# A change to a kernel

A Trainium2 kernel in Tile for eight cores. Each change is traced through the code before it is run; then its result is given, and at the end why.

## The inputs

From the reference program:

~~~python
kernel_name = 'mk_adj_ffn_d1_adj_r2_8a59fe'
~~~

The reference program's inputs, by name, type and shape, before any split over the cores:

~~~text
x: bfloat16 [8, 2048, 128]
adj: bfloat16 [2048, 2048]
L0_gnn_W: bfloat16 [128, 128]
L0_ffn_router_w: bfloat16 [8, 128]
L0_ffn_w1: bfloat16 [8, 128, 128]
L0_ffn_b1: bfloat16 [8, 128]
L0_ffn_w2: bfloat16 [8, 128, 128]
L0_ffn_b2: bfloat16 [8, 128]
~~~

## The kernel

This version passes the check below.

~~~python
import concourse.bass as bass
import concourse.tile as tile
from concourse import mybir
from concourse.libnrt import ArmIdentity, get_fabric
from concourse.masks import make_identity
BF = mybir.dt.bfloat16
F32 = mybir.dt.float32
ALU = mybir.AluOpType
ACT = mybir.ActivationFunctionType
PSUM = bass.MemoryType.PSUM
DRAM = bass.MemoryType.DRAM
ET = mybir.EngineType
E = 8
SHIFT = 0.125
ORDER = (
    "agg P 0 0 0;agg P 0 1 0;agg P 0 1 1;agg P 1 0 0;agg P 1 1 1;agg P 1 0 1;agg P 0 0 1;agg P 1 1 0;"
    "agg P 3 1 0;agg P 3 0 0;agg P 2 1 0;agg P 2 1 1;agg P 2 0 0;agg P 3 0 1;agg P 4 0 0;agg P 2 0 1;"
    "agg P 4 1 1;agg P 4 0 1;agg P 5 0 0;agg P 6 0 1;agg P 6 1 1;agg P 6 0 0;agg P 7 0 0;agg P 7 0 1;"
    "agg P 5 0 1;agg P 7 1 0;agg P 5 1 1;relu D 0 0;w G 5;agg P 4 1 0;relu D 0 1;agg P 3 1 1;agg P 7 1 1;"
    "add D 0;agg P 5 1 0;agg P 6 1 0;bn D 0 0;agg P 0 2 0;bn D 0 1;agg P 1 2 1;relu A 1 0;tpx P 0;relu A 1 1;"
    "ag D 0;agg P 2 2 1;w G 6;agg P 4 2 1;x1T A 0;add D 1;agg P 5 2 1;pow G 0;agg P 0 2 1;bn D 1 1;lg P 0;"
    "agg P 5 2 0;bn D 1 0;tpx P 1;w G 7;enter G;rt D 0;agg P 6 2 1;agg P 6 3 0;x1T A 1;tok G 0 2;agg P 3 2 0;"
    "agg P 1 2 0;ag D 1;agg P 2 2 0;agg P 4 2 0;df D 0;pow G 1;lg P 1;tok D 0 1;agg P 7 2 1;tanh A 0;"
    "agg P 3 2 1;cm D 0;tok D 0 0;ctp P 0;agg P 7 2 0;tok G 0 3;tp P 0 0;tok D 1 0;cT A 0;tp P 0 2;agg P 6 2 0;"
    "rt D 1;cw S 0;agg P 1 3 1;tp P 0 1;tok G 1 1;relu A 2 0;agg P 7 3 1;tp P 0 3;agg P 5 3 1;relu A 2 1;"
    "df D 1;agg P 2 3 1;xt G 0;add D 2;tp P 1 0;tanh A 1;agg P 3 3 0;tokT A 0;cm D 1;agg P 7 3 0;bn D 2 1;"
    "ctp P 1;tpx P 2;bn D 2 0;cb S 0 0;h P 0 0 0;cT A 1;h P 0 0;cw S 1;ag D 2;agg P 3 3 1;cb S 0 1;h P 0 1 0;"
    "gelu A 0 0;x1T D 2;pow G 2;h P 0 1;cb S 0 2;tok D 1 3;lg P 2;tok D 1 2;tp P 1 1;agg P 0 3 0;cb S 0 3;"
    "gelu A 0 1;agg P 0 3 1;h P 0 2 0;tok D 2 1;tok G 2 2;rt D 2;h P 0 2;agg P 1 3 0;cb S 1 0;agg P 4 3 1;"
    "gelu A 0 2;agg P 5 3 0;cmul D 0 0;cb S 1 2;df G 2;agg P 2 3 0;agg P 6 3 1;cmul D 0 1;tp P 1 2;agg P 4 3 0;"
    "tanh A 2;tp P 1 3;h P 0 3 0;cmul G 0 2;cm D 2;relu A 3 0;h P 0 3;ctp P 2;y P 0 0;relu A 3 1;cT D 2;"
    "tokT A 1;add D 3;cw S 2;y P 0 1;tok D 2 3;cb S 1 3;gelu A 0 3;bn D 3 1;tpx P 3;cb S 1 1;og D 0 0;"
    "h P 1 0 0;tok G 2 0;h P 1 0;bn D 3 0;x1T A 3;h P 1 1 0;h P 1 1;ag D 3;gelu A 1 0;snd G 0 0;tp P 2 3;"
    "lg P 3;cb S 2 3;tp P 2 2;cmul D 0 3;tp P 2 1;y P 0 2;pow G 3;cb S 2 2;gelu A 1 1;cb S 2 0;cmul D 1 0;"
    "h P 1 2 0;tp P 2 0;cb S 2 1;h P 1 2;tok G 3 1;rt D 3;y P 0 3;tokT A 2;h P 1 3 0;gelu A 1 2;h P 1 3;"
    "og D 0 1;df G 3;y P 1 0;st S 0 0;cmul D 1 1;gelu A 1 3;snd G 0 1;tok D 3 3;h P 2 0 0;cmul D 1 2;xt G 1;"
    "h P 2 0;y P 1 1;tanh A 3;gelu A 2 0;cm D 3;cmul D 1 3;ctp P 3;y P 1 2;tok G 3 0;tok D 3 2;y P 1 3;cT A 3;"
    "cmul D 2 0;xt G 2;cw S 3;tp P 3 0;h P 2 1 0;og D 1;h P 2 1;st S 0 1;tp P 3 3;h P 2 2 0;gelu A 2 1;h P 2 2;"
    "snd G 1;y P 2 0;xt G 3;gelu A 2 2;tp P 3 1;cmul D 2 1;h P 2 3 0;cb S 3 0;h P 2 3;cb S 3 3;tp P 3 2;"
    "y P 2 1;gelu A 2 3;cb S 3 1;tokT D 3;cmul D 2 2;cb S 3 2;h P 3 0 0;h P 3 0;og D 2 0;h P 3 1 0;h P 3 1;"
    "gelu A 3 0;cmul D 2 3;snd G 2 0;y P 2 2;gelu A 3 1;y P 2 3;cmul D 3 0;st S 1;h P 3 2 0;h P 3 2;og D 2 1;"
    "h P 3 3 0;snd G 2 1;h P 3 3;gelu A 3 2;cmul D 3 1;y P 3 0;st S 2 0;gelu A 3 3;y P 3 1;cmul D 3 2;og D 3 0;"
    "y P 3 2;cmul D 3 3;snd G 3 0;st S 2 1;y P 3 3;og D 3 1;snd G 3 1;st S 3 0;st S 3 1"
)
HALVED = (0, 2, 3)
def input_shard_spec():
    return {"x": (None, ("core_a", "core_b", "hbm"), None)}
def kernel(tc, ins, outs):
    nc = tc.nc
    x, adj = ins["x"], ins["adj"]
    W, rw = ins["L0_gnn_W"], ins["L0_ffn_router_w"]
    w1, b1, w2, b2 = (ins["L0_ffn_" + k] for k in ("w1", "b1", "w2", "b2"))
    out = outs[0]
    sync, act, dve, pool, pe = nc.sync, nc.scalar, nc.vector, nc.gpsimd, nc.tensor
    cms = [
        tc.tile_pool(name="sb", bufs=1),
        tc.tile_pool(name="ps", bufs=1, space=PSUM),
        tc.tile_pool(name="dr", bufs=1, space=DRAM),
        tc.manual_schedule(),
    ]
    sb, ps, dr, _ = [c.__enter__() for c in cms]
    pcount = [0]
    def bank(b, shape, dt=F32):
        pcount[0] += 1
        return ps.tile(shape, dt, name=f"pb{b}_{pcount[0]}", offset=2048 * b)
    hcount = [0]
    def hps():
        hcount[0] += 1
        return bank(4 + 2 * (hcount[0] % 2), [128, 1024])
    xs = sb.tile([128, 8, 2, 128], BF, name="xs")
    arow = sb.tile([128, 2, 2048], BF, name="arow", tag="cb", bufs=4)
    acol = [sb.tile([128, 2, 2, 256], BF, name=f"acol{i}", tag="ge", bufs=16) for i in range(4)]
    w1r = sb.tile([128, E, 128], BF, name="w1r", tag="gc", bufs=8)
    w2r = sb.tile([128, E, 128], BF, name="w2r", tag="gc", bufs=8)
    Wr = sb.tile([128, 128], BF, name="Wr")
    rwr = sb.tile([8, 128], BF, name="rwr")
    b1r = sb.tile([1, E * 128], BF, name="b1r")
    b2x = sb.tile([128, 4, 128], BF, name="b2x")
    junk = sb.tile([128, 512], BF, name="junk")
    dve.memset(junk[:], 0.0)
    xv = x.rearrange("b (p h) f -> p b (h f)", h=2)
    av = adj.rearrange("(rq i jh) n -> i rq jh n", i=4, jh=4)
    sync.dma_start(out=xs[:].rearrange("p b h f -> p b (h f)"), in_=xv)
    pid_a = act.partition_id()
    sync.dma_start(out=Wr[:], in_=W[:, :])
    pid_s = sync.partition_id()
    rv = adj[bass.ds(pid_a * 256, 256), :].rearrange("(p h) m -> p (h m)", h=2)
    act.dma_start(out=arow[:].rearrange("p h m -> p (h m)"), in_=rv)
    for i in range(4):
        eng, pid = ((act, pid_a), (sync, pid_s))[i % 2]
        eng.dma_start(
            out=acol[i][:].rearrange("p j h n -> p (j h) n"), in_=av[i, :, :, bass.ds(pid * 256, 256)]
        )
    sync.dma_start(out=rwr[:], in_=rw[:, :])
    sync.dma_start(out=b1r[:], in_=b1.rearrange("(o e) h -> o (e h)", o=1))
    sync.dma_start(out=w1r[:], in_=w1.rearrange("e d h -> d e h"))
    sync.dma_start(out=w2r[:], in_=w2.rearrange("e h d -> h e d"))
    ident = sb.tile([128, 128], BF, name="ident")
    make_identity(nc, ident[:])
    cen = sb.tile([128, 128], BF, name="cen")
    dve.tensor_scalar(cen[:], ident[:], 1.0 / 128, None, ALU.subtract)
    ones = sb.tile([128, 1], BF, name="ones")
    dve.memset(ones[:], 1.0)
    brow = sb.tile([1, 128], BF, name="brow")
    dve.memset(brow[:], 1.0 / (128 * SHIFT))
    mhalf = sb.tile([128, 4], F32, name="mhalf")
    dve.memset(mhalf[:], -0.5)
    epsc = sb.tile([128, 1], F32, name="epsc")
    dve.memset(epsc[:], 1e-5)
    shiftc = sb.tile([128, 1], F32, name="shiftc")
    dve.memset(shiftc[:], SHIFT)
    tiny = sb.tile([128, 1], F32, name="tiny")
    dve.memset(tiny[:], 1e-30)
    scr = sb.tile([128, 1], F32, name="scr")
    act.activation(scr[:], epsc[:], ACT.Sqrt)
    pool.memset(b2x[:], 0.0)
    cmp_ = [sb.tile([128, 128], BF, name=f"cm{g}") for g in range(4)]
    for c_ in cmp_:
        pool.memset(c_[:], 0.0)
    def warm(n, b):
        jp = bank(b, [128, 512])
        for _ in range(n):
            pe.matmul(jp[:], lhsT=junk[:, 0:128], rhs=junk[:], start=True, stop=True)
    warm(8, 7)
    wps = bank(0, [128, 128])
    xT = sb.tile([128, 16, 128], BF, name="xT")
    xtps = []
    for half in range(2):
        xtp = bank(1 + half, [128, 8, 128], BF)
        for i in range(8):
            t = half * 8 + i
            pe.transpose(xtp[:, i, :], xs[:, t // 2, t % 2, :], ident[:])
        xtps.append(xtp)
    pe.matmul(wps[:], lhsT=cen[:], rhs=Wr[:], start=True, stop=True)
    Wc = sb.tile([128, 128], BF, name="Wc")
    st1 = sb.tile([128, 16, 6], F32, name="st1")
    def stats(lo, hi):
        for t in range(lo, hi):
            dve.bn_stats(st1[:, t, :], xs[:, t // 2, t % 2, :])
    stats(0, 7)
    act.copy(xT[:, 0:8, :], xtps[0][:])
    dve.tensor_copy(xT[:, 8:16, :], xtps[1][:])
    act.copy(Wc[:], wps[:])
    stats(7, 16)
    hps_, hwr = [], {}
    for qd in range(4):
        hp = bank(3 + qd, [128, 2, 2, 128])
        for i in range(4):
            pe.matmul(hp[:, i // 2, i % 2, :], lhsT=xT[:, qd * 4 + i, :], rhs=Wc[:], start=True, stop=True)
        hps_.append(hp)
        if qd >= 2:
            hwr[qd] = sb.tile([128, 2, 2, 128], BF, name=f"hwr{qd}")
            act.copy(hwr[qd][:], hp[:])
    v1 = sb.tile([128, 16], F32, name="v1")
    v2 = sb.tile([128, 16], F32, name="v2")
    dve.tensor_tensor(v1[:], st1[:, :, 1], st1[:, :, 4], ALU.subtract)
    dve.tensor_tensor(v2[:], st1[:, :, 2], st1[:, :, 5], ALU.add)
    dve.scalar_tensor_tensor(v1[:], v1[:], 32.0, v1[:], ALU.mult, ALU.mult)
    dve.tensor_tensor(v1[:], v1[:], v2[:], ALU.add)
    rstd1 = sb.tile([128, 16], F32, name="rstd1")
    act.activation(rstd1[:], v1[:], ACT.Sqrt, scale=1.0 / 128, bias=epsc[:, 0:1])
    dve.reciprocal(rstd1[:], rstd1[:])
    hw = [sb.tile([128, 2, 4, 128], BF, name=f"hw{i}") for i in range(2)]
    def scale(qd):
        eng, src = (dve, hps_[qd]) if qd < 2 else (pool, hwr[qd])
        eng.tensor_tensor(
            hw[qd // 2][:, :, 2 * (qd % 2) : 2 * (qd % 2) + 2, :].rearrange("p h b o -> p b h o"),
            src[:],
            rstd1[:, 4 * qd : 4 * qd + 4].rearrange("p (b h) -> p b h", h=2).unsqueeze(3).to_broadcast([128, 2, 2, 128]),
            ALU.mult,
        )
    for qd in (0, 2, 3):
        scale(qd)
    S = [sb.tile([128, 2, 2, 128], BF, name=f"S{j}") for j in range(8)]
    avw = arow[:].rearrange("p h (rq j k) -> p h j k rq", j=8, k=2)
    sps = {}
    def s_row(j):
        sps[j] = bank((7, 0, 1, 2, 5, 6, 0, 1)[j], [128, 2, 2, 128])
        for k in range(2):
            for h in range(2):
                pe.matmul(sps[j][:, k, h, :], lhsT=avw[:, h, j, k], rhs=ident[:], start=(k == 0 and h == 0), stop=False)
    def s_col(j):
        for k in range(2):
            pe.matmul(
                sps[j][:, k], lhsT=ident[:], rhs=acol[j // 2][:, j % 2, k, :].rearrange("p (c h) -> p h c", h=2),
                start=False, stop=k == 1,
            )
        if j in (3, 5, 7):
            dve.tensor_scalar(S[j][:], sps[j][:], 0.0, None, ALU.max)
        else:
            act.activation(S[j][:], sps[j][:], ACT.Relu)
    dps = bank(7, [128, 2])
    def s_sum(j):
        for k in range(2):
            for h in range(2):
                pe.matmul(
                    dps[:, h : h + 1], lhsT=S[j][:, k, h, :], rhs=ones[:],
                    start=(j == 0 and k == 0 and h == 0), stop=(j == 7 and k == 1 and h == 1),
                )
    for f, js in (
        (s_row, (0, 1, 2, 3)), (s_col, (0, 1)), (s_row, (4, 5)), (s_col, (2, 3)), (s_col, (4, 5)), (s_row, (6, 7)),
        (s_col, (6, 7)), (scale, (1,)), (s_sum, (0, 1, 2, 3, 4, 5)), (lambda n: warm(n, 3), (1,)), (s_sum, (6, 7)),
    ):
        for j in js:
            f(j)
    sqd = sb.tile([128, 2], F32, name="sqd")
    act.activation(sqd[:], dps[:], ACT.Sqrt, bias=tiny[:, 0:1])
    dis = sb.tile([128, 2], F32, name="dis")
    dve.reciprocal(dis[:], sqd[:])
    z = [sb.tile([128, 2, 4, 128], BF, name=f"z{i}") for i in range(2)]
    diag = sb.tile([128, 2, 128], BF, name="diag")
    ndis = sb.tile([128, 2], F32, name="ndis")
    negd = sb.tile([128, 2], F32, name="negd")
    for i in range(2):
        for h in range(2):
            dve.tensor_scalar(z[i][:, h], hw[i][:, h], dis[:, h : h + 1], None, ALU.mult)
        if i == 0:
            dve.scalar_tensor_tensor(negd[:], sqd[:], -1.0, sqd[:], ALU.mult, ALU.mult)
            for h in range(2):
                dve.tensor_scalar(diag[:, h, :], ident[:], negd[:, h : h + 1], None, ALU.mult)
    dve.tensor_scalar(ndis[:], dis[:], -1.0, None, ALU.mult)
    every = [[sb.tile([128, 2, 4, 128], BF, name=f"every{i}_{j}") for j in range(8)] for i in range(2)]
    acm = tc.collective(replica_groups=[list(range(8))], shared_outs=[e[:] for ee in every for e in ee], sems=8)
    ag = acm.__enter__()
    SEMS = [[0], [1], [2, 3], [4, 5], [6, 7], [8, 9, 10], [11, 12, 13], [14, 15]]
    due = [0] * 8
    def trigger(i):
        s_ = next(k for k, v in enumerate(SEMS) if i in v)
        due[s_] += ag.remote_dma_broadcast_einops(
            every[i // 8][i % 8][:], z[i // 8][i % 8 :: 8], remote_sem=ag.sems[s_], repeat="R p h b o -> S (R p) h b o"
        )
    def arrive(s_):
        ag.wait_inc(ag.sems[s_], due[s_], acquire=[every[i // 8][i % 8][:] for i in SEMS[s_]])
    nxt = 0
    for i in range(16):
        trigger(i)
        while nxt < 5 and SEMS[nxt][-1] <= i - 4:
            arrive(nxt)
            nxt += 1
    for t in range(4):
        sync.dma_start(out=b2x[t:32:4, t, :], in_=b2[:, :])
    w1c = sb.tile([128, E, 128], BF, name="w1c")
    w1p = bank(2, [128, 1024])
    for i in range(2):
        pe.matmul(w1p[:, 512 * i : 512 * i + 512], lhsT=cen[:], rhs=w1r[:, 4 * i : 4 * i + 4, :], start=True, stop=False)
        pe.matmul(w1p[:, 512 * i : 512 * i + 512], lhsT=brow[:], rhs=b1r[:, 512 * i : 512 * i + 512], start=False, stop=True)
    act.copy(w1c[:].rearrange("p e h -> p (e h)"), w1p[:])
    warm(1, 6)
    rwp = bank(7, [128, 8], BF)
    pe.transpose(rwp[:, 0:8], rwr[:], ident[0:8, 0:8])
    rwt = sb.tile([128, E], BF, name="rwt")
    dve.tensor_copy(rwt[:], rwp[:, 0:8])
    w2s = sb.tile([128, E, 128], BF, name="w2s")
    dve.tensor_scalar(w2s[:], w2r[:], 0.5, None, ALU.mult)
    dve.tensor_scalar(b2x[:], b2x[:], 0.5, None, ALU.mult)
    act.activation(scr[:], epsc[:], ACT.Gelu)
    acc = [bank(g, [128, 2, 2, 128]) for g in range(4)]
    for g in range(4):
        for h in range(2):
            pe.matmul(
                acc[g][:, h], lhsT=diag[:, h, :], rhs=z[g // 2][:, h, 2 * (g % 2) : 2 * (g % 2) + 2, :],
                start=h == 0, stop=False,
            )
    rwp2 = bank(6, [128, 8])
    pe.matmul(rwp2[:, 0:8], lhsT=cen[:], rhs=rwt[:], start=True, stop=True)
    rwc = sb.tile([128, E], BF, name="rwc")
    dve.tensor_copy(rwc[:], rwp2[:, 0:8])
    rec = [sb.tile([128, 8, 512], BF, name=f"rec{g}") for g in range(4)]
    T = {}
    def new(key, shape, dt=BF, **kw):
        T[key] = sb.tile(shape, dt, name=key.replace(" ", "_"), **kw)
        return T[key]
    def flat(ap):
        return ap.rearrange("p a b c -> p (a b) c")
    left = [16] * 4
    def agg(en, j, g, k):
        left[g] -= 1
        for h in range(2):
            pe.matmul(
                acc[g][:, h], lhsT=S[j][:, k, h, :], rhs=every[g // 2][j][:, k, 2 * (g % 2) : 2 * (g % 2) + 2, :],
                start=False, stop=(left[g] == 0 and h == 1),
            )
    def relu(en, g, h):
        r = T[f"r{g}"] if f"r{g}" in T else new(f"r{g}", [128, 2, 2, 128], tag="r", bufs=2)
        if en is act:
            act.activation(r[:, h], acc[g][:, h], ACT.Relu, scale=ndis[:, h : h + 1])
        else:
            dve.tensor_scalar(r[:, h], acc[g][:, h], ndis[:, h : h + 1], 0.0, ALU.mult, ALU.max)
    def add(en, g):
        x1 = new(f"x1{g}", [128, 4, 128])
        en.tensor_tensor(
            x1[:].rearrange("p (b h) c -> p b h c", h=2), T[f"r{g}"][:].rearrange("p h b c -> p b h c"),
            xs[:, 2 * g : 2 * g + 2], ALU.add,
        )
    def bn(en, g, k):
        st = T[f"st{g}"] if f"st{g}" in T else new(f"st{g}", [128, 4, 6], F32)
        for t in (2 * k, 2 * k + 1):
            dve.bn_stats(st[:, t, :], T[f"x1{g}"][:, t, :])
    def ag_(en, g):
        mv = new(f"mv{g}", [128, 4, 2], F32)
        for t in range(4):
            dve.bn_aggr(mv[:, t, :], T[f"st{g}"][:, t, :])
        dve.tensor_scalar(new(f"ve{g}", [128, 4], F32)[:], mv[:, :, 1], 1e-5, None, ALU.add)
    def pow_(en, g):
        pool.tensor_tensor(new(f"rs{g}", [128, 4], F32)[:], T[f"ve{g}"][:], mhalf[:], ALU.pow)
    def tok(en, g, t):
        tk = T[f"tok{g}"] if f"tok{g}" in T else new(f"tok{g}", [128, 4, 128])
        en.tensor_scalar(
            tk[:, t, :], T[f"x1{g}"][:, t, :], T[f"mv{g}"][:, t, 0:1], T[f"rs{g}"][:, t : t + 1], ALU.subtract, ALU.mult
        )
    def tp(en, g, t):
        pe.transpose(T[f"tp{g}"][:, t, :], T[f"tok{g}"][:, t, :], ident[:])
    def tokT(en, g):
        o_ = new(f"tokT{g}", [128, 4, 128])
        if en is act:
            act.activation(o_[:], T[f"tp{g}"], ACT.Identity, bias=shiftc[:, 0:1])
        else:
            dve.tensor_scalar(o_[:], T[f"tp{g}"], SHIFT, None, ALU.add)
    def tpx(en, g):
        bk = T[f"bk{g}"] = bank(g, [128, 1024], BF)
        T[f"tp{g}"] = bk[:, 0:512].rearrange("p (t c) -> p t c", t=4)
        T[f"px{g}"] = bk[:, 512:1024].rearrange("p (t c) -> p t c", t=4)
        T[f"lp{g}"] = bk[:, 512:576].bitcast(F32).rearrange("p (t e) -> p t e", t=4)
        T[f"cp{g}"] = bk[:, 512:640]
        for t in range(4):
            pe.transpose(T[f"px{g}"][:, t, :], T[f"x1{g}"][:, t, :], ident[:])
    def x1T(en, g):
        o_ = new(f"x1T{g}", [128, 4, 128], tag="x1T", bufs=2)
        (act.copy if en is act else dve.tensor_copy)(o_[:], T[f"px{g}"])
    def lg(en, g):
        for t in range(4):
            pe.matmul(T[f"lp{g}"][:, t, :], lhsT=T[f"x1T{g}"][:, t, :], rhs=rwc[:], start=True, stop=True)
    def rt(en, g):
        l_ = new(f"lg{g}", [128, 4, E], F32)
        dve.tensor_tensor(l_[:], T[f"lp{g}"], T[f"rs{g}"][:].unsqueeze(2).to_broadcast([128, 4, E]), ALU.mult)
        mx = new(f"mx{g}", [128, 4, 8], F32)
        for t in range(4):
            dve.max(mx[:, t, :], l_[:, t, :])
        dve.tensor_tensor(new(f"mk{g}", [128, 4, E], F32)[:], l_[:], mx[:, :, 1:2].to_broadcast([128, 4, E]), ALU.is_ge)
    def df(en, g):
        sm, d_, mx, l_ = new(f"sm{g}", [128, 4], F32), new(f"df{g}", [128, 4, E], F32), T[f"mx{g}"], T[f"lg{g}"]
        en.tensor_tensor(sm[:], mx[:, :, 0], mx[:, :, 1], ALU.add)
        if en is dve:
            dve.scalar_tensor_tensor(d_[:], sm[:].unsqueeze(2).to_broadcast([128, 4, E]), -0.5, l_[:], ALU.mult, ALU.add)
        else:
            pool.tensor_scalar(sm[:], sm[:], 0.5, None, ALU.mult)
            pool.tensor_tensor(d_[:], l_[:], sm[:].unsqueeze(2).to_broadcast([128, 4, E]), ALU.subtract)
    def tanh(en, g):
        act.activation(T[f"df{g}"][:], T[f"df{g}"][:], ACT.Tanh)
    def cm(en, g):
        d_, mk = T[f"df{g}"], T[f"mk{g}"]
        c_ = cmp_[g][:, 0:32].rearrange("p (e t) -> p t e", t=4)
        if en is dve:
            dve.scalar_tensor_tensor(c_, d_[:], 1.0, mk[:], ALU.add, ALU.mult)
        else:
            pool.tensor_scalar(d_[:], d_[:], 1.0, None, ALU.add)
            pool.tensor_tensor(c_, d_[:], mk[:], ALU.mult)
    def xt(en, g):
        pool.tensor_tensor(new(f"xt{g}", [128, 4, 128])[:], T[f"tok{g}"][:], T[f"x1{g}"][:], ALU.add)
    def ctp(en, g):
        pe.transpose(T[f"cp{g}"], cmp_[g][:], ident[:])
    def cT(en, g):
        o_ = new(f"cT{g}", [128, 128])
        (act.copy if en is act else dve.tensor_copy)(o_[:], T[f"cp{g}"])
    def cw(en, g):
        T[f"cd{g}"] = dr.tile([E, 512], BF, name=f"cd{g}")
        sync.dma_start(out=T[f"cd{g}"][:].rearrange("e (t p) -> (e t) p", t=4), in_=T[f"cT{g}"][0:32, :])
    def cb(en, g, e2):
        if f"cb{g}" not in T:
            new(f"cb{g}", [128, 4, 1024], tag="cb", bufs=4)
        n, k, lo, hi = (4, e2 % 2, 256 * (e2 // 2), 256 * (e2 // 2) + 256) if g in HALVED else (2, e2, 0, 512)
        sync.dma_start(
            out=T[f"cb{g}"][:, e2, :].rearrange("p (e t) -> p e t", e=n),
            in_=T[f"cd{g}"][n * k : n * k + n, lo:hi].unsqueeze(0).to_broadcast([128, n, hi - lo]),
        )
    def h_(en, g, e2, i=1):
        if i == 0:
            T[f"hp{g}{e2}"] = hps()
        if g in HALVED:
            for j in (2 * i, 2 * i + 1):
                pe.matmul(
                    T[f"hp{g}{e2}"][:, 256 * j : 256 * j + 256], lhsT=w1c[:, 4 * (e2 % 2) + j, :],
                    rhs=T[f"tokT{g}"][:, 2 * (e2 // 2) : 2 * (e2 // 2) + 2, :].rearrange("p t c -> p (t c)"),
                    start=j % 2 == 0, stop=j % 2 == 1,
                )
            return
        pe.matmul(
            T[f"hp{g}{e2}"][:, 512 * i : 512 * i + 512], lhsT=w1c[:, 2 * e2 + i, :],
            rhs=T[f"tokT{g}"][:].rearrange("p t c -> p (t c)"), start=True, stop=True,
        )
    def gelu(en, g, e2):
        ge = new(f"ge{g}{e2}", [128, 2, 512], tag="ge", bufs=16)
        act.activation(ge[:].rearrange("p a b -> p (a b)"), T[f"hp{g}{e2}"][:], ACT.Gelu)
    def cmul(en, g, e2):
        gc = new(f"gc{g}{e2}", [128, 1024], tag="gc", bufs=8)
        en.tensor_tensor(gc[:], T[f"ge{g}{e2}"][:].rearrange("p a b -> p (a b)"), T[f"cb{g}"][:, e2, :], ALU.mult)
    def y(en, g, e2):
        n, half, k = (4, e2 // 2, e2 % 2) if g in HALVED else (2, 0, e2)
        ts = range(2 * half, 2 * half + 2) if g in HALVED else range(4)
        yk = f"yp{g}{half}"
        if k == 0:
            if g < 3 and half:
                T[yk] = T[f"yp{g}"][:, 2:4, :]
            else:
                T[f"yp{g}"] = bank(0 if half else g, [128, 4, 128])
                T[yk] = T[f"yp{g}"][:, 0 : len(ts), :]
            for t in ts:
                pe.matmul(T[yk][:, t - ts[0], :], lhsT=T[f"cT{g}"][:], rhs=b2x[:, t, :], start=t == ts[0], stop=False)
        for t in ts:
            for i in range(n):
                c = 1024 // n * i + 128 * (t - ts[0])
                pe.matmul(
                    T[yk][:, t - ts[0], :], lhsT=T[f"gc{g}{e2}"][:, c : c + 128], rhs=w2s[:, n * k + i, :],
                    start=False, stop=(k == 8 // n - 1 and i == n - 1 and t == ts[-1]),
                )
    def og(en, g, half=None):
        lo, hi = (0, 4) if half is None else (2 * half, 2 * half + 2)
        dve.tensor_tensor(
            rec[g][:, 0, 128 * lo : 128 * hi].rearrange("p (t c) -> p t c", c=128), T[f"yp{g}{half or 0}"],
            T[f"xt{g}"][:, lo:hi, :], ALU.add,
        )
    def w(en, s_):
        arrive(s_)
        if s_ == 7:
            acm.__exit__(None, None, None)
    PA = {}
    for kk in range(128):
        a = ArmIdentity(kk, n=128)
        PA[a.logical] = a.pa
    shared = [r[:, 1:8, :] for r in rec]
    def mask(s, d):
        return get_fabric().get_dma_mask(s.rid, int(s.se_id), d.rid, int(d.se_id))
    cc = []
    o = out.rearrange("b (r p h) d -> b p r (h d)", r=8, h=2)
    def piece(g, t):
        return (g, 0, 512) if t is None else (g, 256 * t, 256 * t + 256)
    def enter(en):
        cc.append(tc.collective(replica_groups=[list(range(8))], shared_outs=shared, sems=10))
        cc.append(cc[0].__enter__())
    def parts(g, t):
        if g < 3:
            return [(2 * g + (t or 0), 0, 8)]
        return [(6 + 2 * t, 0, 4), (7 + 2 * t, 4, 8)]
    def snd(en, g, t=None):
        h, ps_ = cc[1], parts(g, t)
        g, lo, hi = piece(g, t)
        for arm in tc.SwitchCoreId([ET.Pool], n=128):
            me = arm.logical % 8
            sem = next(s_ for s_, a_, b_ in ps_ if a_ <= me < b_)
            p = PA[arm.logical - me]
            if me != 0:
                h.remote_dma(
                    rec[g][:, me, lo:hi], rec[g][:, 0, lo:hi], remote_sem=h.sems[sem], pid=p.pnc,
                    routing_id=p.rid, dma_engine_mask=mask(arm.pa, p),
                )
            elif g == 0 and lo == 0:
                h.wait_entry_barrier(synchronizes=shared)
    def st(en, g, t=None):
        h, ps_ = cc[1], parts(g, t)
        g, lo, hi = piece(g, t)
        for arm in tc.SwitchCoreId([ET.Pool, ET.SP], n=128):
            if arm.logical % 8 == 0:
                for s_, a_, b_ in ps_:
                    tot = sum(mask(PA[arm.logical + r], arm.pa).bit_count() for r in range(max(a_, 1), b_))
                    h.wait_inc(h.sems[s_], tot, acquire=[rec[g][:, max(a_, 1) : b_, lo:hi]])
                    for b in range(lo // 256, hi // 256):
                        sync.dma_start(out=o[2 * g + b, :, a_:b_], in_=rec[g][:, a_:b_, 256 * b : 256 * b + 256])
    fns = dict(
        agg=agg, relu=relu, add=add, bn=bn, ag=ag_, pow=pow_, tok=tok, tp=tp, tokT=tokT, lg=lg, tpx=tpx, x1T=x1T, rt=rt, df=df, tanh=tanh,
        cm=cm, xt=xt, ctp=ctp, cT=cT, cb=cb, h=h_, gelu=gelu, cmul=cmul, y=y, og=og, w=w, cw=cw, enter=enter, snd=snd, st=st,
    )
    engs = dict(P=pe, A=act, D=dve, G=pool, S=sync)
    for item in ORDER.split(";"):
        nm, en, *args = item.split()
        fns[nm](engs[en], *(int(a_) for a_ in args))
    cc[0].__exit__(None, None, None)
    for c in reversed(cms):
        c.__exit__(None, None, None)
~~~

## The check

Each version is built for the chip and then run in the instruction-level simulator with its race detector on. The run must end, and the outputs must be finite and agree with the reference within bounds. A version can fail by a data race, a semaphore race, a deadlock, NaN or inf, wrong values, a read of memory that it has not written, or a refusal by the build. The simulator fills memory that was never written with NaN and refuses most reads of bytes that still belong to an earlier tile. Tile gives a tile its slot at its first write; tiles of one tag take their slots in the order in which the code first writes them, while other ready work may be reordered; a deadlock over slots is found when the kernel is built.

## Change 1, to the kernel above

~~~diff
--- before.py
+++ after.py
@@ -5,6 +5,7 @@
 from concourse.masks import make_identity
 BF = mybir.dt.bfloat16
 F32 = mybir.dt.float32
+I32 = mybir.dt.int32
 ALU = mybir.AluOpType
 ACT = mybir.ActivationFunctionType
 PSUM = bass.MemoryType.PSUM
@@ -13,36 +14,43 @@
 E = 8
 SHIFT = 0.125
 ORDER = (
-    "agg P 0 0 0;agg P 0 1 0;agg P 0 1 1;agg P 1 0 0;agg P 1 1 1;agg P 1 0 1;agg P 0 0 1;agg P 1 1 0;"
-    "agg P 3 1 0;agg P 3 0 0;agg P 2 1 0;agg P 2 1 1;agg P 2 0 0;agg P 3 0 1;agg P 4 0 0;agg P 2 0 1;"
-    "agg P 4 1 1;agg P 4 0 1;agg P 5 0 0;agg P 6 0 1;agg P 6 1 1;agg P 6 0 0;agg P 7 0 0;agg P 7 0 1;"
-    "agg P 5 0 1;agg P 7 1 0;agg P 5 1 1;relu D 0 0;w G 5;agg P 4 1 0;relu D 0 1;agg P 3 1 1;agg P 7 1 1;"
-    "add D 0;agg P 5 1 0;agg P 6 1 0;bn D 0 0;agg P 0 2 0;bn D 0 1;agg P 1 2 1;relu A 1 0;tpx P 0;relu A 1 1;"
-    "ag D 0;agg P 2 2 1;w G 6;agg P 4 2 1;x1T A 0;add D 1;agg P 5 2 1;pow G 0;agg P 0 2 1;bn D 1 1;lg P 0;"
-    "agg P 5 2 0;bn D 1 0;tpx P 1;w G 7;enter G;rt D 0;agg P 6 2 1;agg P 6 3 0;x1T A 1;tok G 0 2;agg P 3 2 0;"
-    "agg P 1 2 0;ag D 1;agg P 2 2 0;agg P 4 2 0;df D 0;pow G 1;lg P 1;tok D 0 1;agg P 7 2 1;tanh A 0;"
-    "agg P 3 2 1;cm D 0;tok D 0 0;ctp P 0;agg P 7 2 0;tok G 0 3;tp P 0 0;tok D 1 0;cT A 0;tp P 0 2;agg P 6 2 0;"
-    "rt D 1;cw S 0;agg P 1 3 1;tp P 0 1;tok G 1 1;relu A 2 0;agg P 7 3 1;tp P 0 3;agg P 5 3 1;relu A 2 1;"
-    "df D 1;agg P 2 3 1;xt G 0;add D 2;tp P 1 0;tanh A 1;agg P 3 3 0;tokT A 0;cm D 1;agg P 7 3 0;bn D 2 1;"
-    "ctp P 1;tpx P 2;bn D 2 0;cb S 0 0;h P 0 0 0;cT A 1;h P 0 0;cw S 1;ag D 2;agg P 3 3 1;cb S 0 1;h P 0 1 0;"
-    "gelu A 0 0;x1T D 2;pow G 2;h P 0 1;cb S 0 2;tok D 1 3;lg P 2;tok D 1 2;tp P 1 1;agg P 0 3 0;cb S 0 3;"
-    "gelu A 0 1;agg P 0 3 1;h P 0 2 0;tok D 2 1;tok G 2 2;rt D 2;h P 0 2;agg P 1 3 0;cb S 1 0;agg P 4 3 1;"
-    "gelu A 0 2;agg P 5 3 0;cmul D 0 0;cb S 1 2;df G 2;agg P 2 3 0;agg P 6 3 1;cmul D 0 1;tp P 1 2;agg P 4 3 0;"
-    "tanh A 2;tp P 1 3;h P 0 3 0;cmul G 0 2;cm D 2;relu A 3 0;h P 0 3;ctp P 2;y P 0 0;relu A 3 1;cT D 2;"
-    "tokT A 1;add D 3;cw S 2;y P 0 1;tok D 2 3;cb S 1 3;gelu A 0 3;bn D 3 1;tpx P 3;cb S 1 1;og D 0 0;"
-    "h P 1 0 0;tok G 2 0;h P 1 0;bn D 3 0;x1T A 3;h P 1 1 0;h P 1 1;ag D 3;gelu A 1 0;snd G 0 0;tp P 2 3;"
-    "lg P 3;cb S 2 3;tp P 2 2;cmul D 0 3;tp P 2 1;y P 0 2;pow G 3;cb S 2 2;gelu A 1 1;cb S 2 0;cmul D 1 0;"
-    "h P 1 2 0;tp P 2 0;cb S 2 1;h P 1 2;tok G 3 1;rt D 3;y P 0 3;tokT A 2;h P 1 3 0;gelu A 1 2;h P 1 3;"
-    "og D 0 1;df G 3;y P 1 0;st S 0 0;cmul D 1 1;gelu A 1 3;snd G 0 1;tok D 3 3;h P 2 0 0;cmul D 1 2;xt G 1;"
-    "h P 2 0;y P 1 1;tanh A 3;gelu A 2 0;cm D 3;cmul D 1 3;ctp P 3;y P 1 2;tok G 3 0;tok D 3 2;y P 1 3;cT A 3;"
-    "cmul D 2 0;xt G 2;cw S 3;tp P 3 0;h P 2 1 0;og D 1;h P 2 1;st S 0 1;tp P 3 3;h P 2 2 0;gelu A 2 1;h P 2 2;"
-    "snd G 1;y P 2 0;xt G 3;gelu A 2 2;tp P 3 1;cmul D 2 1;h P 2 3 0;cb S 3 0;h P 2 3;cb S 3 3;tp P 3 2;"
-    "y P 2 1;gelu A 2 3;cb S 3 1;tokT D 3;cmul D 2 2;cb S 3 2;h P 3 0 0;h P 3 0;og D 2 0;h P 3 1 0;h P 3 1;"
-    "gelu A 3 0;cmul D 2 3;snd G 2 0;y P 2 2;gelu A 3 1;y P 2 3;cmul D 3 0;st S 1;h P 3 2 0;h P 3 2;og D 2 1;"
-    "h P 3 3 0;snd G 2 1;h P 3 3;gelu A 3 2;cmul D 3 1;y P 3 0;st S 2 0;gelu A 3 3;y P 3 1;cmul D 3 2;og D 3 0;"
-    "y P 3 2;cmul D 3 3;snd G 3 0;st S 2 1;y P 3 3;og D 3 1;snd G 3 1;st S 3 0;st S 3 1"
+    "agg P 0 0 1;agg P 0 1 1;agg P 0 0 0;agg P 0 1 0;agg P 1 1 0;agg P 1 0 1;agg P 1 1 1;agg P 1 0 0;"
+    "agg P 3 1 1;agg P 3 1 0;agg P 2 0 0;agg P 2 0 1;agg P 3 0 1;agg P 3 0 0;agg P 5 0 1;agg P 4 1 0;"
+    "agg P 4 0 0;agg P 5 0 0;agg P 4 0 1;agg P 6 0 0;agg P 7 0 1;agg P 6 0 1;agg P 7 0 0;agg P 4 1 1;"
+    "agg P 5 1 1;relu A 0 0;agg P 6 1 1;relu A 0 1;agg P 7 1 1;w G 5;agg P 5 1 0;add D 0;agg P 6 1 0;"
+    "agg P 2 1 1;bn D 0 0;agg P 7 1 0;bn D 0 1;agg P 2 1 0;tpx P 0;ag D 0;relu A 1 0;agg P 0 2 1;agg P 2 2 1;"
+    "relu A 1 1;agg P 0 2 0;w G 6;pow G 0;x1T A 0;agg P 5 2 0;add D 1;agg P 5 3 1;agg P 1 2 1;bn D 1 0;lg P 0;"
+    "tok G 0 3;agg P 1 3 1;bn D 1 1;agg P 1 2 0;rt D 0;tpx P 1;w G 7;tok G 0 1;agg P 4 2 1;agg P 5 2 1;x1T A 1;"
+    "agg P 7 2 0;df D 0;agg P 3 2 1;tok D 0 2;tanh A 0;agg P 7 2 1;cm D 0;agg P 6 3 0;ag D 1;ctp P 0;tp P 0 3;"
+    "lg P 1;agg P 3 2 0;tok D 0 0;cT A 0;pow G 1;agg P 4 2 0;cw S 0;tp P 0 2;tp P 0 1;tp P 0 0;agg P 6 2 0;"
+    "agg P 7 3 0;tokT D 0;tok G 1 0;agg P 2 2 0;tok D 1 1;agg P 6 2 1;rt D 1;h P 0 0 0;tok G 1 2;h P 0 0;"
+    "relu A 2 0;agg P 4 3 1;relu A 2 1;cb S 0 0;df D 1;h P 0 1 0;enter G;h P 0 1;tok D 1 3;cb S 0 3;tanh A 1;"
+    "add D 2;gelu A 0 0;agg P 6 3 1;cm G 1;cb S 0 1;agg P 4 3 0;bn D 2 1;tpx P 2;xt G 1;agg P 0 3 1;bn D 2 0;"
+    "gelu A 0 1;tp P 1 0;ctp P 1;agg P 2 3 0;ag D 2;h P 0 2 0;h P 0 2;cT A 1;x1T D 2;pow G 2;h P 0 3 0;cw S 1;"
+    "cmul D 0 0;h P 0 3;gelu A 0 2;agg P 0 3 0;cb S 0 2;tp P 1 2;lg P 2;tp P 1 3;tok G 2 1;tok D 2 3;"
+    "agg P 3 3 1;gelu A 0 3;rt D 2;agg P 3 3 0;tp P 1 1;agg P 5 3 0;xt G 0;agg P 2 3 1;tokT A 1;agg P 7 3 1;"
+    "cb S 1 1;df D 2;tp P 2 3;agg P 1 3 0;cmul D 0 1;cb S 1 0;tanh A 2;h P 1 0 0;cb S 1 2;h P 1 0;relu A 3 0;"
+    "cm D 2;cmul D 0 3;y P 0 0;cmul G 0 2;relu A 3 1;gelu A 1 0;add D 3;y P 0 1;tok D 2 2;bn D 3 0;ctp P 2;"
+    "tpx P 3;cT A 2;h P 1 1 0;og D 0 0;h P 1 1;x1T A 3;cw S 2;bn D 3 1;h P 1 2 0;snd G 0 0;cb S 1 3;h P 1 2;"
+    "gelu A 1 1;ag D 3;tok G 2 0;y P 0 2;cmul D 1 0;y P 0 3;gelu A 1 2;pow G 3;cmul D 1 1;tp P 2 2;h P 1 3 0;"
+    "cb S 2 0;og D 0 1;lg P 3;tp P 2 1;tp P 2 0;cmul G 1 2;cb S 2 2;h P 1 3;rt D 3;y P 1 0;tokT A 2;cb S 2 1;"
+    "cb S 2 3;gelu A 1 3;y P 1 1;tok D 3 0;df D 3;h P 2 0 0;h P 2 0;og D 1 0;tanh A 3;h P 2 1 0;cm D 3;"
+    "snd G 1 0;tok D 3 1;tp P 3 0;gelu A 2 0;ctp P 3;h P 2 1;tok D 3 2;snd G 0 1;y P 1 2;cT D 3;tok G 3 3;"
+    "cmul D 1 3;cw S 3;gelu A 2 1;st S 0 0;tp P 3 1;h P 2 2 0;cmul D 2 0;h P 2 2;xt G 3;y P 1 3;cmul D 2 1;"
+    "gelu A 2 2;h P 2 3 0;h P 2 3;og D 1 1;tp P 3 2;cr S 3;tp P 3 3;y P 2 0;cmul D 2 2;snd G 1 1;gelu A 2 3;"
+    "st S 1 0;xt G 2;y P 2 1;tokT D 3;st S 0 1;cmul D 2 3;h P 3 0 0;h P 3 0;h P 3 1 0;og D 2 0;h P 3 1;"
+    "gelu A 3 0;sh D 3 0;snd G 2 0;y P 2 2;sh D 3 1;st S 1 1;gelu A 3 1;y P 2 3;cmul D 3 0;h P 3 2 0;h P 3 2;"
+    "og D 2 1;h P 3 3 0;cmul D 3 1;h P 3 3;gelu A 3 2;snd G 2 1;y P 3 0;sh D 3 3;st S 2 0;gelu A 3 3;y P 3 1;"
+    "og D 3 0;cmul D 3 3;snd G 3 0;sh D 3 2;y P 3 3;st S 2 1;og D 3 2;cmul D 3 2;snd G 3 2;st S 3 0;y P 3 2;"
+    "og D 3 1;st S 3 1;snd G 3 1"
 )
-HALVED = (0, 2, 3)
+def unit(g, e2):
+    if g == 3 and e2 >= 2:
+        return 8, 0, 128 * e2, 128 * e2 + 128, e2 - 1
+    half = e2 // 2
+    return 4, 4 * (e2 % 2), 256 * half, 256 * half + 256, half
+def piece(g, p):
+    return (128 * p + 128, 128 * p + 256) if g == 3 and p else (256 * p, 256 * p + 256)
 def input_shard_spec():
     return {"x": (None, ("core_a", "core_b", "hbm"), None)}
 def kernel(tc, ins, outs):
@@ -69,6 +77,7 @@
         return bank(4 + 2 * (hcount[0] % 2), [128, 1024])
     xs = sb.tile([128, 8, 2, 128], BF, name="xs")
     arow = sb.tile([128, 2, 2048], BF, name="arow", tag="cb", bufs=4)
+    cs = sb.tile([128, E, 512], BF, name="cs", tag="cb", bufs=4)
     acol = [sb.tile([128, 2, 2, 256], BF, name=f"acol{i}", tag="ge", bufs=16) for i in range(4)]
     w1r = sb.tile([128, E, 128], BF, name="w1r", tag="gc", bufs=8)
     w2r = sb.tile([128, E, 128], BF, name="w2r", tag="gc", bufs=8)
@@ -117,6 +126,7 @@
     cmp_ = [sb.tile([128, 128], BF, name=f"cm{g}") for g in range(4)]
     for c_ in cmp_:
         pool.memset(c_[:], 0.0)
+    pool.memset(cs[:].rearrange("p e t -> p (e t)").bitcast(I32), 0)
     def warm(n, b):
         jp = bank(b, [128, 512])
         for _ in range(n):
@@ -368,56 +378,63 @@
     def cb(en, g, e2):
         if f"cb{g}" not in T:
             new(f"cb{g}", [128, 4, 1024], tag="cb", bufs=4)
-        n, k, lo, hi = (4, e2 % 2, 256 * (e2 // 2), 256 * (e2 // 2) + 256) if g in HALVED else (2, e2, 0, 512)
+        n, e0, lo, hi, _ = unit(g, e2)
         sync.dma_start(
             out=T[f"cb{g}"][:, e2, :].rearrange("p (e t) -> p e t", e=n),
-            in_=T[f"cd{g}"][n * k : n * k + n, lo:hi].unsqueeze(0).to_broadcast([128, n, hi - lo]),
-        )
+            in_=T[f"cd{g}"][e0 : e0 + n, lo:hi].unsqueeze(0).to_broadcast([128, n, hi - lo]),
+        )
+    def cr(en, g):
+        sync.dma_start(
+            out=cs[0:128:32].rearrange("q e t -> q (e t)"),
+            in_=T[f"cd{g}"][:].rearrange("e t -> (e t)").unsqueeze(0).to_broadcast([4, 4096]),
+        )
+    def sh(en, g, e2):
+        n, e0, lo, hi, _ = unit(g, e2)
+        c_ = cs[:].rearrange("p e t -> p (e t)").bitcast(I32).rearrange("p (e t) -> p e t", e=E)[:, e0 : e0 + n, lo // 2 : hi // 2]
+        dve.stream_shuffle(c_, c_, [0] * 32)
     def h_(en, g, e2, i=1):
         if i == 0:
             T[f"hp{g}{e2}"] = hps()
-        if g in HALVED:
-            for j in (2 * i, 2 * i + 1):
-                pe.matmul(
-                    T[f"hp{g}{e2}"][:, 256 * j : 256 * j + 256], lhsT=w1c[:, 4 * (e2 % 2) + j, :],
-                    rhs=T[f"tokT{g}"][:, 2 * (e2 // 2) : 2 * (e2 // 2) + 2, :].rearrange("p t c -> p (t c)"),
-                    start=j % 2 == 0, stop=j % 2 == 1,
-                )
-            return
-        pe.matmul(
-            T[f"hp{g}{e2}"][:, 512 * i : 512 * i + 512], lhsT=w1c[:, 2 * e2 + i, :],
-            rhs=T[f"tokT{g}"][:].rearrange("p t c -> p (t c)"), start=True, stop=True,
-        )
+        n, e0, lo, hi, _ = unit(g, e2)
+        js = range(n // 2 * i, n // 2 * i + n // 2)
+        for j in js:
+            pe.matmul(
+                T[f"hp{g}{e2}"][:, (hi - lo) * j : (hi - lo) * (j + 1)], lhsT=w1c[:, e0 + j, :],
+                rhs=T[f"tokT{g}"][:].rearrange("p t c -> p (t c)")[:, lo:hi], start=j == js[0], stop=j == js[-1],
+            )
     def gelu(en, g, e2):
         ge = new(f"ge{g}{e2}", [128, 2, 512], tag="ge", bufs=16)
         act.activation(ge[:].rearrange("p a b -> p (a b)"), T[f"hp{g}{e2}"][:], ACT.Gelu)
     def cmul(en, g, e2):
         gc = new(f"gc{g}{e2}", [128, 1024], tag="gc", bufs=8)
-        en.tensor_tensor(gc[:], T[f"ge{g}{e2}"][:].rearrange("p a b -> p (a b)"), T[f"cb{g}"][:, e2, :], ALU.mult)
+        n, e0, lo, hi, _ = unit(g, e2)
+        c_ = T[f"cb{g}"][:, e2, :].rearrange("p (e t) -> p e t", e=n) if g < 3 else cs[:, e0 : e0 + n, lo:hi]
+        en.tensor_tensor(
+            gc[:].rearrange("p (e t) -> p e t", e=n), T[f"ge{g}{e2}"][:].rearrange("p a b -> p (a b)").rearrange("p (e t) -> p e t", e=n),
+            c_, ALU.mult,
+        )
     def y(en, g, e2):
-        n, half, k = (4, e2 // 2, e2 % 2) if g in HALVED else (2, 0, e2)
-        ts = range(2 * half, 2 * half + 2) if g in HALVED else range(4)
-        yk = f"yp{g}{half}"
-        if k == 0:
-            if g < 3 and half:
-                T[yk] = T[f"yp{g}"][:, 2:4, :]
+        n, e0, lo, hi, p = unit(g, e2)
+        ts, yk = range(lo // 128, hi // 128), f"yp{g}{p}"
+        if e0 == 0:
+            if g < 3 and p:
+                T[yk] = T[f"yp{g}0"]
             else:
-                T[f"yp{g}"] = bank(0 if half else g, [128, 4, 128])
-                T[yk] = T[f"yp{g}"][:, 0 : len(ts), :]
+                T[yk] = bank(p - 1 if p else g, [128, 4, 128])
             for t in ts:
-                pe.matmul(T[yk][:, t - ts[0], :], lhsT=T[f"cT{g}"][:], rhs=b2x[:, t, :], start=t == ts[0], stop=False)
+                pe.matmul(T[yk][:, t, :], lhsT=T[f"cT{g}"][:], rhs=b2x[:, t, :], start=t == ts[0], stop=False)
         for t in ts:
             for i in range(n):
-                c = 1024 // n * i + 128 * (t - ts[0])
+                c = (hi - lo) * i + 128 * (t - ts[0])
                 pe.matmul(
-                    T[yk][:, t - ts[0], :], lhsT=T[f"gc{g}{e2}"][:, c : c + 128], rhs=w2s[:, n * k + i, :],
-                    start=False, stop=(k == 8 // n - 1 and i == n - 1 and t == ts[-1]),
+                    T[yk][:, t, :], lhsT=T[f"gc{g}{e2}"][:, c : c + 128], rhs=w2s[:, e0 + i, :],
+                    start=False, stop=(e0 + n == E and i == n - 1 and t == ts[-1]),
                 )
-    def og(en, g, half=None):
-        lo, hi = (0, 4) if half is None else (2 * half, 2 * half + 2)
+    def og(en, g, p):
+        lo, hi = piece(g, p)
         dve.tensor_tensor(
-            rec[g][:, 0, 128 * lo : 128 * hi].rearrange("p (t c) -> p t c", c=128), T[f"yp{g}{half or 0}"],
-            T[f"xt{g}"][:, lo:hi, :], ALU.add,
+            rec[g][:, 0, lo:hi].rearrange("p (t c) -> p t c", c=128), T[f"yp{g}{p}"][:, lo // 128 : hi // 128, :],
+            T[f"xt{g}"][:, lo // 128 : hi // 128, :], ALU.add,
         )
     def w(en, s_):
         arrive(s_)
@@ -432,42 +449,40 @@
         return get_fabric().get_dma_mask(s.rid, int(s.se_id), d.rid, int(d.se_id))
     cc = []
     o = out.rearrange("b (r p h) d -> b p r (h d)", r=8, h=2)
-    def piece(g, t):
-        return (g, 0, 512) if t is None else (g, 256 * t, 256 * t + 256)
     def enter(en):
         cc.append(tc.collective(replica_groups=[list(range(8))], shared_outs=shared, sems=10))
         cc.append(cc[0].__enter__())
-    def parts(g, t):
+    def parts(g, p):
         if g < 3:
-            return [(2 * g + (t or 0), 0, 8)]
-        return [(6 + 2 * t, 0, 4), (7 + 2 * t, 4, 8)]
-    def snd(en, g, t=None):
-        h, ps_ = cc[1], parts(g, t)
-        g, lo, hi = piece(g, t)
+            return [(2 * g + p, 0, 8)]
+        b = 8 if p else 6
+        return [(b, 0, 4), (b + 1, 4, 8)]
+    def snd(en, g, p):
+        h = cc[1]
+        lo, hi = piece(g, p)
         for arm in tc.SwitchCoreId([ET.Pool], n=128):
             me = arm.logical % 8
-            sem = next(s_ for s_, a_, b_ in ps_ if a_ <= me < b_)
-            p = PA[arm.logical - me]
+            sem = next(s_ for s_, a_, b_ in parts(g, p) if a_ <= me < b_)
+            d = PA[arm.logical - me]
             if me != 0:
                 h.remote_dma(
-                    rec[g][:, me, lo:hi], rec[g][:, 0, lo:hi], remote_sem=h.sems[sem], pid=p.pnc,
-                    routing_id=p.rid, dma_engine_mask=mask(arm.pa, p),
+                    rec[g][:, me, lo:hi], rec[g][:, 0, lo:hi], remote_sem=h.sems[sem], pid=d.pnc,
+                    routing_id=d.rid, dma_engine_mask=mask(arm.pa, d),
                 )
-            elif g == 0 and lo == 0:
+            elif g == 0 and p == 0:
                 h.wait_entry_barrier(synchronizes=shared)
-    def st(en, g, t=None):
-        h, ps_ = cc[1], parts(g, t)
-        g, lo, hi = piece(g, t)
+    def st(en, g, b):
+        h, k = cc[1], 2 if (g, b) == (3, 1) else 1
         for arm in tc.SwitchCoreId([ET.Pool, ET.SP], n=128):
             if arm.logical % 8 == 0:
-                for s_, a_, b_ in ps_:
-                    tot = sum(mask(PA[arm.logical + r], arm.pa).bit_count() for r in range(max(a_, 1), b_))
-                    h.wait_inc(h.sems[s_], tot, acquire=[rec[g][:, max(a_, 1) : b_, lo:hi]])
-                    for b in range(lo // 256, hi // 256):
-                        sync.dma_start(out=o[2 * g + b, :, a_:b_], in_=rec[g][:, a_:b_, 256 * b : 256 * b + 256])
+                for s_, a_, b_ in parts(g, b):
+                    r0 = max(a_, 1)
+                    tot = k * sum(mask(PA[arm.logical + r], arm.pa).bit_count() for r in range(r0, b_))
+                    h.wait_inc(h.sems[s_], tot, acquire=[rec[g][:, r0:b_, 256 * b : 256 * b + 256]])
+                    sync.dma_start(out=o[2 * g + b, :, a_:b_], in_=rec[g][:, a_:b_, 256 * b : 256 * b + 256])
     fns = dict(
         agg=agg, relu=relu, add=add, bn=bn, ag=ag_, pow=pow_, tok=tok, tp=tp, tokT=tokT, lg=lg, tpx=tpx, x1T=x1T, rt=rt, df=df, tanh=tanh,
-        cm=cm, xt=xt, ctp=ctp, cT=cT, cb=cb, h=h_, gelu=gelu, cmul=cmul, y=y, og=og, w=w, cw=cw, enter=enter, snd=snd, st=st,
+        cm=cm, xt=xt, ctp=ctp, cT=cT, cb=cb, h=h_, gelu=gelu, cmul=cmul, y=y, og=og, w=w, cw=cw, cr=cr, sh=sh, enter=enter, snd=snd, st=st,
     )
     engs = dict(P=pe, A=act, D=dve, G=pool, S=sync)
     for item in ORDER.split(";"):
~~~

### Trace

1. The diff, in order.
 - `I32` added. `ORDER` rewritten: group 3 loses `cb` and gains `cr` and `sh`; group 3 has pieces 0, 1, 2; `cm G 1` moves to Pool.
 - `HALVED` replaced by `unit` and `piece`.
 - `cs` `[128, 8, 512]` BF added under tag `cb`, with a Pool memset through an I32 view.
 - `cb`, `h_`, `cmul`, `y` re-indexed by `unit`, and `og` by `piece`; group 3 outputs use banks 3, 0, 1.
 - `cr` is a DMA of `cd3` into partitions 0, 32, 64, 96; `sh` is an in-place `stream_shuffle`.
 - `parts`, `snd`, `st`: sems 8 and 9 take two sends per peer, and `st` waits for twice the count.

2. Tag `cb`, 4 slots: first writes are `arow`, `cs`, `cb0`, `cb1`, `cb2`. All need 8192 bytes (2·2048·2, 8·512·2, 4·1024·2). The fifth, `cb2`, needs a slot back. `arow` is last read in `s_row(7)`, far earlier. `cs` lives to the end and no `cb S 3` remains, so no sixth tile comes. SBUF does not grow.

3. `unit` by hand. Groups 0 to 2: e2=0 gives (4,0,0,256,0), e2=1 (4,4,0,256,0), e2=2 (4,0,256,512,1), e2=3 (4,4,256,512,1). Group 3: e2=0 and 1 are the same as above; e2=2 gives (8,0,256,384,1); e2=3 gives (8,0,384,512,2). `piece(3,·)` gives 0:256, 256:384, 384:512. These agree.

4. `h_`: n=4 writes 256-wide columns, two per bank. n=8 writes 128-wide, j=0..3 in columns 0:512 and j=4..7 in 512:1024. `start=j == js[0]` clears the whole bank's bits once, and the later j find clear bits and overwrite on disjoint columns, which is one of the idioms the Trainium skill's PSUM page gives. Every column is written before `gelu`. The buffers alternate 4-5 and 6-7; `h P 3 2 0` comes after `gelu A 3 0`.

5. Does the new `ORDER` still contain all aggregates? Group 0 has 16 entries, the last `agg P 7 0 0`, before `relu A 0 0`. Group 1 ends at `agg P 2 1 0` before `relu A 1 0`; group 2 ends at `agg P 6 2 1` before `relu A 2 0`; group 3 ends at `agg P 1 3 0` before `relu A 3 0`; 16 each. Arrivals: `w G 5` covers j 0..2 of the second half and precedes `agg P 0 2 1`; `w G 6` (j 3..5) precedes `agg P 5 2 0`; `w G 7` (j 6, 7) precedes `agg P 7 2 0`. Nothing reads early.

6. The chain per group. `pow G` follows `ag D` and precedes every `tok` and `rt` of that group. All four `tp` precede each `tokT` (`tp P 3 3` before `tokT D 3`). `rt D g` precedes `ctp P g`, which overwrites the logits at columns 512:640. `cm G 1` takes the Pool branch, with SBUF operands only. `x1T` and `r`, two slots each: `x1T D 2` follows `lg P 0`, `x1T A 3` follows `lg P 1`; `relu A 2 0` follows `add D 0`, `relu A 3 0` follows `add D 1`. No read is of an unmade tile.

7. `cr`: `cs[0:128:32]` is 4 partitions by 4096 elements, and the source is `cd3` flat, 4096, broadcast to 4. The partition step is in dim 0, as in `b2x[t:32:4, t, :]`. `cw S 3` precedes it; Tile orders the DRAM write and read.

8. `sh`: the I32 view has 256 words per expert. Slices by e2: experts 0:4 words 0:128; 4:8 words 0:128; 0:8 words 128:192; 0:8 words 192:256. Together they cover the tile. Are unwritten partitions read? The shuffle streams all 128 partitions, and `pool.memset(cs[:]...bitcast(I32), 0)` has filled them. Mask `[0] * 32` makes each quadrant copy its partition 0, which `cr` filled. Partition 0 is rewritten with itself, so the in-place form loses nothing.

9. Does the I32 view spoil bf16 pairs? The vector page says integer operands are converted and exact only below 2^24, while it also gives reinterpreting bf16 as INT32 for copies as a same-bytes move. A shuffle is a move by the reshape block, with no arithmetic asked. The page does not say directly which holds for the shuffle; this stays a small residual risk.

10. Order of `sh` and `cmul`: `sh D 3 0` and `sh D 3 1` before `cmul D 3 0`; `sh D 3 3` before `cmul D 3 3`; `sh D 3 2` before `cmul D 3 2`. `cs[:, e0 : e0 + n, lo:hi]` matches the shuffled slice, and Tile supplies the waits on one engine too. `gc`: 18 tiles over 8 slots; by the ninth, `w1r` and `w2r` are done with, and each later one follows `y` steps placed earlier.

11. `y`: `e0 == 0` marks the first unit of each piece. For groups 0 to 2, p=1 reuses the same tile and writes t=2, 3; `og D g 0` precedes `y P g 2`, and its same-bank read is tracked on that tile. Group 3: p=0 in bank 3, p=2 in bank 1 with t=3 only, p=1 in bank 0 with t=2 only. Bank 1's last readers, `og D 1 1`, and bank 0's, `og D 0 1`, come earlier. `stop` uses `e0 + n == E`, true at e2=1, 2, 3 in group 3. `gc` column `(hi - lo) * i` with `w2s[:, e0 + i]` pairs expert with expert. `og` slices `lo // 128`, the same t that `y` wrote.

12. Semaphores: indices 0..9 of `sems=10`. Groups 0 to 2 use 2g+p. Sem 6 and 7 serve piece 0 of group 3; 8 and 9 serve pieces 1 and 2. Each peer adds its mask's bit count twice, and `k` is 2 at (3, 1), so the wait needs every increment. No partial count can meet it. The acquire, `256 * b : 256 * b + 256`, covers 256:512.

13. `st S 3 1` stands before `snd G 3 1`. Does this hang? The leader's Pool waits there, while its own `snd` arm is empty (`me != 0` is false, and g is 3). The other cores have no work in `st` and go on to send `snd G 3 1`. The leader's row 0 is written by `og D 3 2` and `og D 3 1`, both before the store. How the builder joins the arms' dependencies is not shown; the printed lines give no cycle.

14. Earlier `st` items hold the leader's SP and Pool, `cr S 3` included, until peers send. Peers need nothing from the leader after the entry barrier, which `snd G 0 0` waits for and which follows `enter G`. That closes as well.

15. No fault was found. The riskiest access is the shuffle over the full `cs`, closed by the I32 memset and by `cr`; next is the late `snd G 3 1`, closed by the leader's empty arm. The forecast is a pass, with the residual risk in the int32 shuffle and the inverted last pair.

Verdict before the run: it passes the check (chance of passing: 80 in 100).

### Result

The version passed the check.

## Why change 1 passed

A near version read memory that it had not written, or went out of bounds:

~~~text
concourse.bass_interp.WorkerFailure: Worker process crashed during simulation: 2 (exit code 1), 3 (exit code 1), 4 (exit code 1), 5 (exit code 1), 7 (exit code 1), 8 (exit code 1)
Worker 2 raised RuntimeError: Attempt to read data for sbuf tensor cs3_1422 (id: 167) accessed memory that's potentially conflicting with
- arow_105 (line 79, id: 7)
(The other workers' errors are in this exception's `raised`, and on stderr.)
~~~

From that version to this one:

~~~diff
--- before.py
+++ after.py
@@ -78,4 +78,5 @@
     xs = sb.tile([128, 8, 2, 128], BF, name="xs")
     arow = sb.tile([128, 2, 2048], BF, name="arow", tag="cb", bufs=4)
+    cs = sb.tile([128, E, 512], BF, name="cs", tag="cb", bufs=4)
     acol = [sb.tile([128, 2, 2, 256], BF, name=f"acol{i}", tag="ge", bufs=16) for i in range(4)]
     w1r = sb.tile([128, E, 128], BF, name="w1r", tag="gc", bufs=8)
@@ -126,4 +127,5 @@
     for c_ in cmp_:
         pool.memset(c_[:], 0.0)
+    pool.memset(cs[:].rearrange("p e t -> p (e t)").bitcast(I32), 0)
     def warm(n, b):
         jp = bank(b, [128, 512])
@@ -383,18 +385,12 @@
         )
     def cr(en, g):
-        new(f"cs{g}", [128, 4, 1024], tag="cb", bufs=4)
         sync.dma_start(
-            out=T[f"cs{g}"][0:128:32].rearrange("q a b -> q (a b)"),
+            out=cs[0:128:32].rearrange("q e t -> q (e t)"),
             in_=T[f"cd{g}"][:].rearrange("e t -> (e t)").unsqueeze(0).to_broadcast([4, 4096]),
         )
     def sh(en, g, e2):
-        if f"cb{g}" not in T:
-            new(f"cb{g}", [128, 4, 1024], tag="cb", bufs=4)
         n, e0, lo, hi, _ = unit(g, e2)
-        dve.stream_shuffle(
-            T[f"cb{g}"][:, e2, :].bitcast(I32).rearrange("p (e t) -> p e t", e=n),
-            T[f"cs{g}"][:].rearrange("p a b -> p (a b)").bitcast(I32).rearrange("p (e t) -> p e t", e=E)[:, e0 : e0 + n, lo // 2 : hi // 2],
-            [0] * 32,
-        )
+        c_ = cs[:].rearrange("p e t -> p (e t)").bitcast(I32).rearrange("p (e t) -> p e t", e=E)[:, e0 : e0 + n, lo // 2 : hi // 2]
+        dve.stream_shuffle(c_, c_, [0] * 32)
     def h_(en, g, e2, i=1):
         if i == 0:
@@ -412,5 +408,10 @@
     def cmul(en, g, e2):
         gc = new(f"gc{g}{e2}", [128, 1024], tag="gc", bufs=8)
-        en.tensor_tensor(gc[:], T[f"ge{g}{e2}"][:].rearrange("p a b -> p (a b)"), T[f"cb{g}"][:, e2, :], ALU.mult)
+        n, e0, lo, hi, _ = unit(g, e2)
+        c_ = T[f"cb{g}"][:, e2, :].rearrange("p (e t) -> p e t", e=n) if g < 3 else cs[:, e0 : e0 + n, lo:hi]
+        en.tensor_tensor(
+            gc[:].rearrange("p (e t) -> p e t", e=n), T[f"ge{g}{e2}"][:].rearrange("p a b -> p (a b)").rearrange("p (e t) -> p e t", e=n),
+            c_, ALU.mult,
+        )
     def y(en, g, e2):
         n, e0, lo, hi, p = unit(g, e2)
~~~

The riskiest access is `dve.stream_shuffle(c_, c_, [0] * 32)`. Its operand spans all 128 partitions of `cs`, while `cr` writes only `cs[0:128:32]`, that is partitions 0, 32, 64 and 96. The mask uses partition 0 of each quadrant, but the instruction still reads the other 124. `pool.memset(cs[:].rearrange("p e t -> p (e t)").bitcast(I32), 0)` writes every byte of the tile first, so those rows are `cs`'s own zeros.

The near version had no such line. There `cr` made `cs3` with `tag="cb", bufs=4`. The first writes under that tag were `arow`, `cb0`, `cb1`, `cb2`, then `cs3`, so the fifth tile took `arow`'s slot. Its DMA filled four rows, and the shuffle over `T[f"cs{g}"][:]` met the rest. The message names exactly that pair: reading `cs3_1422` "potentially conflicting with" `arow_105`.

The deciding rule comes from the check and the message: the simulator refuses most reads of bytes that still belong to an earlier tile, this shuffle's included, even if the result discards them. Allocating `cs` second and shuffling in place also removes the sixth tile, `cb3`. Now `cb2` is the fifth, and its `cb` DMAs fill all 128 partitions of each slice before use.

The trace in hindsight. The forecast was right. Step 8 decided it: the shuffle streams 128 partitions, `cr` fills four, and the memset covers the rest; step 2 found the slots. Step 13 is false at "The leader's Pool waits there": `h.wait_inc` without `block_collective=True` executes nothing and holds no engine, so in this step it is the store that reads the acquired `rec` slices that waits, not Pool. Step 14 is false for the same reason at "hold the leader's SP and Pool": SP is held by its store, Pool is not. Both reached the right end, no hang. The run settles step 9's doubt in the simulator only, where the I32 shuffle kept the bf16 pairs; a chip was not run. It also closes step 13's doubt about the inverted last pair, `st S 3 1` before `snd G 3 1`.

To carry over. When a partition shuffle is fed by a DMA into only a few rows, check that every partition it streams was written under that tile's own name, above all in a pool tag with fewer slots than tiles.
